# A change to a kernel

A Trainium2 kernel in raw Bass for eight cores. Each change is traced through the code before it is run; then its result is given, and at the end why.

## The inputs

From the reference program:

~~~python
kernel_name = 'mk_seq_preln_d1_jaxref_1024_f5beac'
def setup_inputs(seed: int = 0):
    np.random.seed(seed)
    _w = jnp.asarray
    def _L0_attn_setup():
        import jax, jax.numpy as jnp
        import numpy as np
        HEADS = 16
        key = jax.random.key(seed)
        k0, k1, k2, k3 = jax.random.split(key, 4)
        B, S, E, D = (4, 2048, 1024, 64)
        return {'x': jax.random.normal(k0, (B, S, E), dtype=jnp.float32), 'Wq': jax.random.normal(k1, (E, D), dtype=jnp.float32) * E ** (-0.5), 'Wk': jax.random.normal(k2, (E, D), dtype=jnp.float32) * E ** (-0.5), 'Wv': jax.random.normal(k3, (E, D), dtype=jnp.float32) * E ** (-0.5)}
    _L0_attn_in = _L0_attn_setup()
    def _L0_ffn_setup():
        import jax, jax.numpy as jnp
        import numpy as np
        DIM = 1024
        def _reference_tuple_inner(x, W_r, W_k, W_v, mu_r, mu_k):
            B, T, C = x.shape
            x_prev = jnp.concatenate([jnp.zeros((B, 1, C), x.dtype), x[:, :-1, :]], axis=1)
            xr = mu_r * x + (1.0 - mu_r) * x_prev
            xk = mu_k * x + (1.0 - mu_k) * x_prev
            r = jax.nn.sigmoid(jnp.einsum('btc,dc->btd', xr, W_r))
            k = jnp.einsum('btc,dc->btd', xk, W_k)
            k_act = jnp.square(jax.nn.relu(k))
            out = r * jnp.einsum('btc,dc->btd', k_act, W_v)
            new_state = x[:, -1, :]
            return (out, new_state)
        key = jax.random.key(seed)
        ks = jax.random.split(key, 6)
        B, T, C = (8, 2048, DIM)
        x = jax.random.normal(ks[0], (B, T, C), dtype=jnp.float32)
        s = 1.0 / np.sqrt(C)
        W_r = jax.random.uniform(ks[1], (C, C), jnp.float32, -s, s)
        W_k = jax.random.uniform(ks[2], (C, C), jnp.float32, -s, s)
        W_v = jax.random.uniform(ks[3], (C, C), jnp.float32, -s, s)
        mu_r = jax.random.uniform(ks[4], (C,), jnp.float32)
        mu_k = jax.random.uniform(ks[5], (C,), jnp.float32)
        return {'x': x, 'W_r': W_r, 'W_k': W_k, 'W_v': W_v, 'mu_r': mu_r, 'mu_k': mu_k}
    _L0_ffn_in = _L0_ffn_setup()
    _d = {
        "L0_attn_x": _L0_attn_in["x"],
        "L0_attn_Wq": _L0_attn_in["Wq"],
        "L0_attn_Wk": _L0_attn_in["Wk"],
        "L0_attn_Wv": _L0_attn_in["Wv"],
        "L0_ffn_W_r": _L0_ffn_in["W_r"],
        "L0_ffn_W_k": _L0_ffn_in["W_k"],
        "L0_ffn_W_v": _L0_ffn_in["W_v"],
        "L0_ffn_mu_r": _L0_ffn_in["mu_r"],
        "L0_ffn_mu_k": _L0_ffn_in["mu_k"],
    }
    _x0 = _d["L0_attn_x"]
    _d["L0_attn_x"] = jax.random.normal(jax.random.fold_in(jax.random.key(seed), 1), (4, 4096, 1024), dtype=_x0.dtype)
    del _x0
    return _d
~~~

## The kernel

This version passes the check below. Parts that the changes do not touch are left out, as marked.

~~~python
import numpy as np
from contextlib import ExitStack
import concourse.bass as bass
import concourse.mybir as mybir
from concourse.bass_utils import run_bass_kernel_spmd
F32 = mybir.dt.float32
BF16 = mybir.dt.bfloat16
AF = mybir.ActivationFunctionType
ALU = mybir.AluOpType
AX = mybir.AxisListType
S = 4096
C = 1024
D = 64
CT = 8
KT = 32
TT = 32
TOWN = 16
EPS = 1e-5
RC = 1.0 / C
NPT = 16
NA = 8
NF2 = 20
NB = 64
FBLK = [1, 2, 3, 0]
LN2SEQ = [3] + list(range(4, 16)) + [0, 1, 2]
LN2OUT = list(range(16))
_PROGRAM_CACHE = {}
# ... lines 28 to 55 left out
def build_program():
    nc = bass.Bass("TRN2", target_bir_lowering=False)
    x_in = nc.dram_tensor("x_in", [S, C], F32, kind="ExternalInput").ap()
    wqk_in = nc.dram_tensor("wqk_in", [128, 8 * 128], F32, kind="ExternalInput").ap()
    wv_in = nc.dram_tensor("wv_in", [128, 8 * D], F32, kind="ExternalInput").ap()
    wr_in = nc.dram_tensor("wr_in", [128, 8 * C], F32, kind="ExternalInput").ap()
    wk_in = nc.dram_tensor("wk_in", [128, 8 * C], F32, kind="ExternalInput").ap()
    wv2_in = nc.dram_tensor("wv2_in", [128, 8 * C], F32, kind="ExternalInput").ap()
    mu_in = nc.dram_tensor("mu_in", [128, 16], F32, kind="ExternalInput").ap()
    xh_in = nc.dram_tensor("xh_in", [128, 8], F32, kind="ExternalInput").ap()
    hmask_in = nc.dram_tensor("hmask_in", [128, 1], F32, kind="ExternalInput").ap()
    idsw_in = nc.dram_tensor("idsw_in", [128, 256], F32, kind="ExternalInput").ap()
    y_out = nc.dram_tensor("y_out", [2048, C], F32, kind="ExternalOutput").ap()
    groups = unit_order()
    units = [u for g in groups for u in g]
    NU = len(units)
# ... lines 72 to 78 left out
    for n, g in enumerate(groups):
        for u in g:
            e_ = len(ell_col)
            if u == g[0]:
                g_first[e_] = n
            k_ = pieces.get(u[0], 0)
            ell_col.append(8 * u[0] + k_)
            pieces[u[0]] = k_ + 1
            last_unit[u[0]] = e_
            if u[1] == 3072:
                halo_unit[u[0]] = e_
            cnt += 2 if u[2] == 1024 else 1
            ps_after.append(cnt)
    f_of = [u % 2 if u < NF2 else (u - NF2 + 2) % 3 for u in range(NU)]
    f_prev = [max([p for p in range(u) if f_of[p] == f_of[u]], default=-1) for u in range(NU)]
    out_after = {}
    out_pos = {}
    for u in range(NB, NU):
        ready = [k for k in range(KT) if k not in out_pos and last_unit[k] + 4 <= u]
        if ready and (u - NB) % 2 == 0:
            kt = min([k for k in ready if k >= 16], default=ready[0])
            out_after[u] = kt
# ... lines 101 to 107 left out
    with ctx:
        idsw = e(nc.sbuf_tensor("idsw", [128, 256], BF16))
        mu = e(nc.sbuf_tensor("mu", [128, 16], F32))
        hmask = e(nc.sbuf_tensor("hmask", [128, 1], F32))
        xh = e(nc.sbuf_tensor("xh", [128, 8], F32))
        onesf = e(nc.sbuf_tensor("onesf", [128, 128], F32))
        mhalf = e(nc.sbuf_tensor("mhalf", [128, 2], F32))
        dumb = e(nc.sbuf_tensor("dumb", [128, 4], F32))
        bnst = e(nc.sbuf_tensor("bnst", [128, 4, 12], F32))
        ag = e(nc.sbuf_tensor("ag", [128, TT, 2], F32))
        nmean = e(nc.sbuf_tensor("nmean", [128, TT], F32))
        vpe = e(nc.sbuf_tensor("vpe", [128, TT], F32))
        rstd = e(nc.sbuf_tensor("rstd", [128, TT], F32))
        so = e(nc.sbuf_tensor("so", [128, TOWN], F32))
        sp = e(nc.sbuf_tensor("sp", [128, TOWN], F32))
        nmean2 = e(nc.sbuf_tensor("nmean2", [128, TOWN], F32))
        vpe2 = e(nc.sbuf_tensor("vpe2", [128, TOWN], F32))
        rstd2 = e(nc.sbuf_tensor("rstd2", [128, TOWN], F32))
        nmr2 = e(nc.sbuf_tensor("nmr2", [128, TOWN], F32))
        negm = e(nc.sbuf_tensor("negm", [128, KT], F32))
        ellp = e(nc.sbuf_tensor("ellp", [128, KT * 8], F32))
        ell = e(nc.sbuf_tensor("ell", [128, KT], F32))
        rell = e(nc.sbuf_tensor("rell", [128, KT], F32))
        hx = e(nc.sbuf_tensor("hx", [128, 16], F32))
        hs = e(nc.sbuf_tensor("hs", [128, 8], F32))
        hz = e(nc.sbuf_tensor("hz", [128, 8], F32))
        junkL = e(nc.sbuf_tensor("junkL", [128, 3, 1024 + KT], BF16))
        vs = e(nc.sbuf_tensor("vs", [128, KT * D], BF16))
        def opens(cms):
            return [cm.__enter__() for cm in cms]
        def closes(cms):
            for cm in reversed(cms):
                cm.__exit__(None, None, None)
        wqk_cm = [nc.sbuf_tensor("wqk", [128, 8, 128], BF16),
                  nc.sbuf_tensor("wv", [128, 8, D], BF16)]
        wqk, wv = opens(wqk_cm)
        closes(wqk_cm)
        xf_cm = [nc.sbuf_tensor("xf", [128, TOWN, D], F32)]
        xf, = [e(cm) for cm in xf_cm]
        p0_cm = [nc.sbuf_tensor("P0", [128, 16, 2048], BF16)]
        P0, = opens(p0_cm)
        closes(p0_cm)
        x1_cm = [nc.sbuf_tensor("x1", [128, TOWN, C], F32)]
        x1, = [e(cm) for cm in x1_cm]
        r1a_cm = [nc.sbuf_tensor("xst", [128, 8, C], F32),
                  nc.sbuf_tensor("zst", [128, 8, C], BF16),
                  nc.sbuf_tensor("zT", [128, 2, 8, 1024], BF16)]
        xst, zst, zT = opens(r1a_cm)
        closes(r1a_cm)
        r1b_cm = [nc.sbuf_tensor("wr", [128, 8, C], BF16),
                  nc.sbuf_tensor("wk", [128, 8, C], BF16),
                  nc.sbuf_tensor("wv2", [128, 8, C], BF16),
                  nc.sbuf_tensor("z1T", [128, 8, 1040], BF16)]
        wr, wk, wv2, z1T = [e(cm) for cm in r1b_cm]
        fold_cm = [nc.sbuf_tensor("fold", [128, 896], F32)]
        fold, = opens(fold_cm)
        closes(fold_cm)
        r1c_cm = [nc.sbuf_tensor("xr", [128, 8, 512], BF16),
                  nc.sbuf_tensor("z1", [128, 2, C], BF16),
                  nc.sbuf_tensor("z1k", [128, C], BF16),
                  nc.sbuf_tensor("fill1", [128, 448], F32)]
        xr, z1, z1k, _f1 = [e(cm) for cm in r1c_cm]
        r2a_cm = [nc.sbuf_tensor("qk1", [128, S], BF16),
                  nc.sbuf_tensor("qk2", [128, S], BF16),
                  nc.sbuf_tensor("Prot", [128, 4, 2048], BF16),
                  nc.sbuf_tensor("junk", [128, 3, 1024], BF16),
                  nc.sbuf_tensor("vT", [128, 2, 512], BF16),
                  nc.sbuf_tensor("v_sb", [128, 4, 2, 4, D], BF16)]
        qk1, qk2, Prot, junk, vT, v_sb = opens(r2a_cm)
        closes(r2a_cm)
        r2b_cm = [nc.sbuf_tensor("dxk", [128, 2, 8, 512], BF16),
                  nc.sbuf_tensor("rr", [128, 4, C], BF16),
                  nc.sbuf_tensor("ka", [128, 8, 512], BF16),
                  nc.sbuf_tensor("tmp", [128, C], F32),
                  nc.sbuf_tensor("out_tok", [128, TOWN, D], F32),
                  nc.sbuf_tensor("rl", [128, 2, 1024], BF16)]
# ... lines 184 to 186 left out
        F = [e(nc.psum_tensor(f"F{i}", [128, 1024], F32)) for i in range(2)]
        tx_cm = [nc.psum_tensor(f"tx{i}", [128, 8, 128], BF16) for i in range(2)]
        tx = opens(tx_cm)
        closes(tx_cm)
        F.append(e(nc.psum_tensor("F2", [128, 1024], F32)))
        tb_cm = [nc.psum_tensor(f"tb{i}", [128, 8, 128], BF16) for i in range(2)]
        tb = opens(tb_cm)
        closes(tb_cm)
        tf_cm = [nc.psum_tensor(f"tf{i}", [128, 512], F32) for i in range(2)]
        tf = opens(tf_cm)
        closes(tf_cm)
        acc = e(nc.psum_tensor("acc", [128, TOWN, D], F32))
        sem = lambda name: e(nc.semaphore(name))
        D_ID = sem("D_ID")
        D_WQK = sem("D_WQK")
        D_WV = sem("D_WV")
        D_C = sem("D_C")
        D_X = [sem(f"D_X{s}") for s in range(8)]
        D_ZT = [sem(f"D_ZT{s}") for s in range(8)]
        D_R = [sem(f"D_R{t}") for t in range(TOWN)]
        D_WR = sem("D_WR")
        D_WK = sem("D_WK")
        D_WV2 = sem("D_WV2")
        D_T2 = [sem(f"D_T2{i}") for i in range(2)]
        D_Y = sem("D_Y")
        V_C = sem("V_C")
        V_ST = sem("V_ST")
        G_ST = sem("G_ST")
        G_Z = sem("G_Z")
        P_T = sem("P_T")
        A_T = sem("A_T")
        V_T = sem("V_T")
        P_QK = sem("P_QK")
        V_QK = sem("V_QK")
        P_SW = sem("P_SW")
        V_SW = sem("V_SW")
        P_V = sem("P_V")
        V_V = sem("V_V")
        P_VT = sem("P_VT")
        V_VT = sem("V_VT")
        P_MX = sem("P_MX")
        V_MX = sem("V_MX")
        P_S = sem("P_S")
        A_EXP = sem("A_EXP")
        V_VS = sem("V_VS")
        P_O = sem("P_O")
        A_TOK = sem("A_TOK")
        G_XF = sem("G_XF")
        V_X1 = sem("V_X1")
        V_ST2 = sem("V_ST2")
        R_ST2 = sem("R_ST2")
        V_NM = sem("V_NM")
        A_SD = sem("A_SD")
        A_Z1 = sem("A_Z1")
        P_T2 = sem("P_T2")
        V_T2 = sem("V_T2")
        A_T2 = sem("A_T2")
        G_C0 = sem("G_C0")
        V_D = sem("V_D")
        V_XR = sem("V_XR")
        V_XK = sem("V_XK")
        P_R = sem("P_R")
        A_SIG = sem("A_SIG")
        P_K = sem("P_K")
        A_RL = sem("A_RL")
        A_KA = sem("A_KA")
        P_F = sem("P_F")
        V_TMP = sem("V_TMP")
        V_Y = sem("V_Y")
        P_H = sem("P_H")
        V_H = sem("V_H")
        G_H = sem("G_H")
        block = e(nc.Block())
        def own_p(kt):
            return P0[:, kt, :] if kt < 16 else Prot[:, kt % 4, :]
        zt_n = lambda i: 16 * ((i - NPT) // 8 + 1)
        def vkt(kt):
            return v_sb[:, kt // 8, (kt // 4) % 2, kt % 4, :]
        c_blk = lambda q: 16 + 512 * (FBLK[q] % 2)
        xr_n = lambda q, j: 8 + j if q == 0 else 2 * q + 10 + j // 2
        xk_n = lambda q: 8 + q
        LN2GRP = [(3, 10), (10, 16), (0, 3)]
        ln2_grp = lambda t_: 0 if 3 <= t_ < 10 else 1 if t_ >= 10 else 2
        x1_n = lambda q, j: 2 + 4 * q + j
        NP2 = 3
        X1SEQ = [1, 0, 2, 3, 4]
        vx1_n = lambda s: (X1SEQ.index(s) if s < 5 else s) + 1
        FSEQ = []
        for q in range(4):
            FSEQ += [("R", q, j) for j in range(1 if q else 0, 4 if q < 3 else 3)]
            FSEQ += [("K", q, k_) for k_ in range(4)]
            FSEQ += [("R", q + 1, 0) if q < 3 else ("R", 3, 3)]
            FSEQ += [("V", q, j) for j in range(4)]
        f_at = {p: i for i, p in enumerate(FSEQ)}
        f_unit = lambda *p: F[f_at[p] % 3]
        t2_n = lambda s: 16 * ((s - NP2) // 2 + 1)
        @block.sync
        def _(sy):
            def load_x(i):
                if i >= 8:
                    sy.wait_ge(G_Z, i - 7)
                sy.dma_start(out=xst[:, i % 8, :],
                             in_=x_in[i * 128:(i + 1) * 128, :]).then_inc(D_X[i % 8], 16)
            def turn_z(i):
                sc = i // 8
                sy.wait_ge(G_Z, i + 1)
                if i % 8 == 0:
                    sy.wait_ge(P_QK, 2 * (sc - 2) + 2)
                    sy.wait_ge(P_V, 2 * (sc - 2) + 2)
                sy.dma_start_transpose(
                    out=zT[:, sc % 2, :, (i % 8) * 128:(i % 8 + 1) * 128],
                    in_=zst[:, i % 8, :]).then_inc(D_ZT[i % 8], 16)
            for i in range(24):
                load_x(i)
            turn_z(16)
            turn_z(17)
            load_x(24)
            load_x(25)
            for i in range(18, 24):
                turn_z(i)
            for i in range(26, TT):
                load_x(i)
            sy.dma_start(out=mu[:, :], in_=mu_in).then_inc(D_C, 16)
            sy.dma_start(out=hmask[:, :], in_=hmask_in).then_inc(D_C, 16)
            sy.dma_start(out=xh[:, :], in_=xh_in).then_inc(D_C, 16)
            for i in range(24, TT):
                turn_z(i)
            for t_ in range(TOWN):
                sy.wait_ge(P_O, out_pos[t_] + 1)
                sy.dma_start(out=x1[:, t_, :],
# ... lines 317 to 322 left out
            for q in range(4):
                if q < 3:
                    for j in range(4):
                        s = x1_n(q + 1, j) - 1
                        t_ = LN2SEQ[s] if s < 16 else 3
                        c0 = 16 + 128 * (t_ % 8)
                        if s < 16:
                            sy.wait_ge(A_Z1, s + 1)
                        else:
                            sy.wait_ge(D_T2[s % 2], t2_n(s - 2))
                        if q >= 1:
                            sy.wait_ge(V_XK, xk_n(q - 1))
                        sy.dma_start_transpose(
                            out=z1T[:, :, c0:c0 + 128],
                            in_=z1[:, s % 2, :] if s < 16 else z1k[:, :]
                            ).then_inc(D_T2[s % 2], 16)
                for j in range(4):
                    t_ = 4 * FBLK[q] + j
                    for h in range(2 if 4 * q + j == 15 else 1):
                        cs = slice(512 * h, 512 * h + 512) if 4 * q + j == 15 else slice(0, C)
                        sy.wait_ge(V_Y, 4 * q + j + 1 + h)
                        sy.dma_start(out=y_out[t_ * 128:(t_ + 1) * 128, cs],
                                     in_=x1[:, t_, cs]).then_inc(D_Y, 16)
            sy.wait_ge(D_Y, 16 * (TOWN + 1))
        @block.gpsimd
        def _(g):
# ... lines 349 to 353 left out
            def scale(a, w, n):
                g.wait_ge(V_ST, 3 * (a + w))
                g.tensor_scalar(nmean[:, a:a + w], ag[:, a:a + w, 0], -1.0, None,
                                ALU.mult).then_inc(G_ST, 1)
                g.tensor_scalar(vpe[:, a:a + w], ag[:, a:a + w, 1], EPS, None,
                                ALU.add).then_inc(G_ST, 1)
                g.wait_ge(G_ST, 3 * n + 2)
                g.tensor_tensor(rstd[:, a:a + w], vpe[:, a:a + w],
                                bass.AP(mhalf, 0, [[2, 128], [0, w]]),
                                ALU.pow).then_inc(G_ST, 1)
                g.wait_ge(G_ST, 3 * n + 3)
            def apply(i):
                if NPT <= i - 8:
                    g.wait_ge(D_ZT[i % 8], zt_n(i - 8))
                elif i >= 8:
                    g.wait_ge(P_T, i - 7)
                g.tensor_scalar(zst[:, i % 8, :], xst[:, i % 8, :],
                                nmean[:, i:i + 1], rstd[:, i:i + 1],
                                ALU.add, ALU.mult).then_inc(G_Z, 1)
# ... lines 373 to 382 left out
            g.dma_start(out=wr[:, :, :].rearrange("p a b -> p (a b)"),
                        in_=wr_in).then_inc(D_WR, 16)
            for t_ in range(TOWN):
                g.wait_ge(D_R[t_], 16)
                n = 4 * t_
                g.tensor_tensor(fold[:, 0:512], x1[:, t_, 0:512], x1[:, t_, 512:1024],
                                ALU.add).then_inc(G_XF, 1)
                g.wait_ge(G_XF, n + 1)
                g.tensor_tensor(fold[:, 512:768], fold[:, 0:256], fold[:, 256:512],
                                ALU.add).then_inc(G_XF, 1)
                g.wait_ge(G_XF, n + 2)
                g.tensor_tensor(fold[:, 768:896], fold[:, 512:640], fold[:, 640:768],
                                ALU.add).then_inc(G_XF, 1)
                g.wait_ge(G_XF, n + 3)
                g.tensor_tensor(xf[:, t_, :], fold[:, 768:832], fold[:, 832:896],
                                ALU.add).then_inc(G_XF, 1)
                if t_ == 4:
                    g.dma_start(out=wk[:, :, :].rearrange("p a b -> p (a b)"),
                                in_=wk_in).then_inc(D_WK, 16)
                if t_ == 8:
                    g.dma_start(out=wv2[:, :, :].rearrange("p a b -> p (a b)"),
                                in_=wv2_in).then_inc(D_WV2, 16)
            for i in (1, 2):
                a, b = LN2GRP[i]
                g.wait_ge(V_ST2, 7 * i + 6)
                g.wait_ge(R_ST2, i)
                g.tensor_tensor(rstd2[:, a:b], vpe2[:, a:b],
                                bass.AP(mhalf, 0, [[2, 128], [0, b - a]]),
                                ALU.pow).then_inc(R_ST2, 1)
# ... lines 412 to 417 left out
        def _(v):
# ... lines 419 to 421 left out
            def stats_a(i):
                v.wait_ge(D_X[i % 8], 16 * (i // 8 + 1))
                v.bn_stats(bnst[:, i % 4, 0:6], xst[:, i % 8, 0:512]).then_inc(V_ST, 1)
            def stats_b(i):
                v.bn_stats(bnst[:, i % 4, 6:12], xst[:, i % 8, 512:1024]).then_inc(V_ST, 1)
                v.wait_ge(V_ST, 3 * i + 2)
                v.bn_aggr(ag[:, i, :], bnst[:, i % 4, :]).then_inc(V_ST, 1)
            def stats(i):
                stats_a(i)
                stats_b(i)
            def t_evac(i):
                v.wait_ge(P_T, i + 1)
                v.tensor_copy(zT[:, i // 8, :, (i % 8) * 128:(i % 8 + 1) * 128],
                              tx[i % 2][:, :, :]).then_inc(V_T, 1)
            def qk_evac(n):
                v.wait_ge(P_QK, n + 1)
                v.tensor_copy(qk1[:, n * 512:(n + 1) * 512], tf[0][:, :]).then_inc(V_QK, 1)
            def sw_evac(n):
                v.wait_ge(P_SW, n + 1)
                v.tensor_copy(qk2[:, n * 512:(n + 1) * 512], tf[1][:, :]).then_inc(V_SW, 1)
            def v_evac(sc):
                v.wait_ge(P_V, 2 * sc + 2)
                v.tensor_copy(vT[:, sc % 2, :], tf[1][:, :]).then_inc(V_V, 1)
            def vt_evac(sc):
                v.wait_ge(P_VT, sc + 1)
                v.tensor_copy(v_sb[:, sc, :, :, :],
                              tb[1][:, 0:4, :].rearrange("p m (h d) -> p h m d", d=D)
                              ).then_inc(V_VT, 1)
            def mx(n):
                v.wait_ge(P_MX, n + 1)
                v.reduce_max(negm[:, 4 * n:4 * n + 4],
                             tf[0][:, :].rearrange("p (a b) -> p a b", b=128),
                             axis=AX.X, negate=True).then_inc(V_MX, 1)
# ... lines 455 to 524 left out
            for kt in range(KT):
# ... lines 526 to 531 left out
                v.tensor_scalar(vs[:, kt * D:(kt + 1) * D], vkt(kt),
                                rell[:, kt:kt + 1], None, ALU.mult).then_inc(V_VS, 1)
            def ln2_x1(s):
                t_ = LN2SEQ[s]
                v.wait_ge(D_R[t_], 16)
                v.wait_ge(G_XF, 4 * t_ + 4)
                v.tensor_tensor(
                    x1[:, t_, :], x1[:, t_, :],
                    bass.AP(out_tok, t_ * D, [[TOWN * D, 128], [0, 16], [1, D]]),
                    ALU.add).then_inc(V_X1, 1)
            def ln2_stats(i):
                a, b = LN2GRP[i]
                n = 7 * i
                o = out_tok[:, a:b, :]
                w = w8[:, 0:b - a, :]
                od = od8[:, 0:b - a, :]
                v.reduce_sum(so[:, a:b], o, axis=AX.X).then_inc(V_ST2, 1)
                if i:
                    v.wait_ge(V_ST2, n)
                v.scalar_tensor_tensor(w, xf[:, a:b, :], 0.125, o,
                                       ALU.mult, ALU.add).then_inc(V_ST2, 1)
                v.wait_ge(V_ST2, n + 1)
                v.scalar_tensor_tensor(od, bass.AP(so, a, [[TOWN, 128], [1, b - a], [0, D]]),
                                       -1.0 / D, o, ALU.mult, ALU.add).then_inc(V_ST2, 1)
                v.wait_ge(V_ST2, n + 3)
                v.tensor_tensor(w, w, od, ALU.mult).then_inc(V_ST2, 1)
                v.wait_ge(V_ST2, n + 4)
                v.reduce_sum(sp[:, a:b], w, axis=AX.X).then_inc(V_ST2, 1)
                v.wait_ge(V_ST2, n + 5)
                v.scalar_tensor_tensor(vpe2[:, a:b], sp[:, a:b], 1.0 / D, vpe[:, a:b],
                                       ALU.mult, ALU.add).then_inc(V_ST2, 1)
                v.scalar_tensor_tensor(nmean2[:, a:b], so[:, a:b], -1.0 / D, ag[:, a:b, 0],
                                       ALU.mult, ALU.subtract).then_inc(V_ST2, 1)
            def ln2_shift(i):
                a, b = LN2GRP[i]
                if i == 0:
                    v.wait_ge(A_SD, 1)
                    v.reciprocal(rstd2[:, a:b], vpe2[:, a:b]).then_inc(R_ST2, 1)
                v.wait_ge(V_ST2, 7 * i + 7)
                v.wait_ge(R_ST2, i + 1)
                v.tensor_tensor(nmr2[:, a:b], nmean2[:, a:b], rstd2[:, a:b],
                                ALU.mult).then_inc(V_NM, 1)
            def mix_d(c0, w, o, q, n_d):
                v.tensor_tensor(dxk[:, q % 2, :, o:o + w], z1T[:, :, c0:c0 + w],
                                z1T[:, :, c0 - 1:c0 + w - 1], ALU.subtract).then_inc(V_D, 1)
                v.wait_ge(V_D, n_d)
            def mix_r(c0, w, o, q):
                for ct in range(CT):
                    ins = v.scalar_tensor_tensor(
                        xr[:, ct, o:o + w], dxk[:, q % 2, ct, o:o + w], mu[:, ct:ct + 1],
                        z1T[:, ct, c0 - 1:c0 + w - 1], ALU.mult, ALU.add)
                    if ct == CT - 1 or q == 0 and o == 0:
                        ins.then_inc(V_XR, 1)
            def mix_k(q):
                c0 = c_blk(q)
                v.wait_ge(V_XR, xr_n(q, 3))
                for ct in range(CT):
                    ins = v.scalar_tensor_tensor(
                        dxk[:, q % 2, ct, :], dxk[:, q % 2, ct, :], mu[:, 8 + ct:9 + ct],
                        z1T[:, ct, c0 - 1:c0 + 511], ALU.mult, ALU.add)
                    if ct == CT - 1 or q == 0:
                        ins.then_inc(V_XK, 1)
            v.wait_ge(A_TOK, 2)
            v.wait_ge(G_XF, 4 * TOWN)
            ln2_stats(0)
            ln2_x1(X1SEQ[0])
            ln2_shift(0)
            ln2_x1(X1SEQ[1])
            v.wait_ge(P_H, 2)
            v.tensor_copy(hs[:, 7:8], F[0][:, 0:1]).then_inc(V_H, 1)
            ln2_x1(X1SEQ[2])
            ln2_x1(X1SEQ[3])
            v.wait_ge(P_T2, 2)
            v.tensor_copy(z1T[:, :, c_blk(0) - 1:c_blk(0)],
                          tx[0][:, :, 127:128]).then_inc(V_T2, 1)
            v.wait_ge(D_C, 48)
            v.wait_ge(A_T2, 1)
            v.wait_ge(V_T2, 1)
            mix_d(c_blk(0), 128, 0, 0, 1)
            mix_r(c_blk(0), 128, 0, 0)
            ln2_x1(X1SEQ[4])
            v.wait_ge(A_T2, 2)
            mix_d(c_blk(0) + 128, 128, 128, 0, 2)
            mix_r(c_blk(0) + 128, 128, 128, 0)
            v.wait_ge(D_T2[1], t2_n(3))
            mix_d(c_blk(0) + 256, 128, 256, 0, 3)
            mix_r(c_blk(0) + 256, 128, 256, 0)
            v.wait_ge(D_T2[0], t2_n(4))
            mix_d(c_blk(0) + 384, 128, 384, 0, 4)
            mix_r(c_blk(0) + 384, 128, 384, 0)
            for q in range(4):
                mix_k(q)
                if q == 1:
                    v.wait_ge(P_H, 3)
                    v.wait_ge(V_H, 3)
                    v.reduce_sum(hs[:, 0:2],
                                 tf[1][:, 0:16].rearrange("p (a b) -> p a b", b=8),
                                 axis=AX.X).then_inc(V_H, 1)
                    v.wait_ge(V_H, 4)
                    v.tensor_scalar(hs[:, 5:7], hs[:, 0:2], RC, None,
                                    ALU.mult).then_inc(V_H, 1)
                    v.wait_ge(V_H, 5)
                    v.tensor_tensor(hs[:, 2:3], hs[:, 5:6], hs[:, 5:6],
                                    ALU.mult).then_inc(V_H, 1)
                    v.wait_ge(V_H, 6)
                    v.scalar_tensor_tensor(hs[:, 3:4], hs[:, 6:7], EPS, hs[:, 2:3],
                                           ALU.add, ALU.subtract).then_inc(V_H, 1)
                if q == 0:
                    v.wait_ge(V_H, 1)
                    v.tensor_scalar(hx[:, 0:8], xh[:, :], hs[:, 7:8], None,
                                    ALU.add).then_inc(V_H, 1)
                    v.wait_ge(V_H, 2)
                    v.tensor_tensor(hx[:, 8:16], hx[:, 0:8], hx[:, 0:8],
                                    ALU.mult).then_inc(V_H, 1)
                    ln2_x1(5)
                    ln2_x1(6)
                    v.wait_ge(A_TOK, 3)
                    ln2_stats(1)
                    ln2_x1(7)
                    ln2_shift(1)
                    ln2_x1(8)
                    ln2_stats(2)
                    ln2_shift(2)
                if q == 1:
                    for s in range(9, 13):
                        ln2_x1(s)
                if q == 2:
                    for s in range(13, 16):
                        ln2_x1(s)
                    v.wait_ge(G_H, 1)
                    v.tensor_scalar(hz[:, :], hx[:, 0:8], hs[:, 5:6], hs[:, 4:5],
                                    ALU.subtract, ALU.mult).then_inc(V_H, 1)
                    v.wait_ge(V_H, 8)
                    v.tensor_scalar(z1T[:, :, 15], hz[:, :], hmask[:, 0:1], None,
                                    ALU.mult).then_inc(V_H, 1)
                    v.wait_ge(V_H, 9)
                if q < 3:
                    if q == 0:
                        v.wait_ge(G_C0, 1)
                    if q >= 1:
                        v.wait_ge(P_K, 4 * q)
                    for h in range(2):
                        c0 = c_blk(q + 1) + 256 * h
                        for s in (x1_n(q + 1, 2 * h) - 1, x1_n(q + 1, 2 * h + 1) - 1):
                            v.wait_ge(D_T2[s % 2], t2_n(s))
                        mix_d(c0, 256, 256 * h, q + 1, 5 + 2 * q + h)
                        v.wait_ge(P_R, 4 * q + 2 * h + 2)
                        mix_r(c0, 256, 256 * h, q + 1)
                for j in range(4):
                    t_ = 4 * FBLK[q] + j
                    v.wait_ge(P_F, 4 * q + j + 1)
                    v.wait_ge(A_SIG, 4 * q + j + 1)
                    if q or j:
                        v.wait_ge(V_Y, 4 * q + j)
                    if 4 * q + j < 15:
                        v.tensor_tensor(tmp[:, :], f_unit("V", q, j)[:, :], rr[:, j, :],
                                        ALU.mult).then_inc(V_TMP, 1)
                        v.wait_ge(V_TMP, 4 * q + j + 1)
                        v.tensor_tensor(x1[:, t_, :], x1[:, t_, :], tmp[:, :],
                                        ALU.add).then_inc(V_Y, 1)
                    else:
                        for h in range(2):
                            cs = slice(512 * h, 512 * h + 512)
                            v.wait_ge(P_F, 16 + h)
                            v.tensor_tensor(tmp[:, cs], f_unit("V", q, j)[:, cs], rr[:, j, cs],
                                            ALU.mult).then_inc(V_TMP, 1)
# ... lines 698 to 701 left out
        def _(t):
            ident = idsw[:, 0:128]
            swap = idsw[:, 128:256]
            def T(i):
                t.wait_ge(G_Z, i + 1)
                if i - 2 >= NA:
                    t.wait_ge(V_T, i - 1 - NA)
                elif i >= 2:
                    t.wait_ge(A_T, i - 1)
                for ct in range(CT):
                    ins = t.transpose(tx[i % 2][:, ct, :],
                                      zst[:, i % 8, ct * 128:(ct + 1) * 128], ident)
                ins.then_inc(P_T, 1)
            def QK(n):
# ... lines 716 to 719 left out
                elif n < 4:
                    t.wait_ge(V_T, 4 * n + 4 - NA)
                else:
                    for i in range(4 * n, 4 * n + 4):
                        t.wait_ge(D_ZT[i % 8], zt_n(i))
# ... lines 725 to 732 left out
            def SW(n):
                t.wait_ge(V_QK, n + 1)
                if n % 2:
                    t.wait_ge(V_SW, n)
                elif n:
                    t.wait_ge(V_VT, n // 2)
                t.matmul(tf[1][:, :], swap, qk1[:, n * 512:(n + 1) * 512],
                         start=True, stop=True, skip_group_check=True).then_inc(P_SW, 1)
            def MX(n):
                h = slice(64, 128) if n else slice(0, 64)
                kk, qq = (qk1, qk2) if n else (qk2, qk1)
                t.wait_ge(V_QK, n + 1)
                if n == 0:
                    t.wait_ge(V_SW, 1)
                for a in range(4):
                    kt = 4 * n + a
                    ins = t.matmul(tf[0][:, a * 128:(a + 1) * 128],
                                   kk[h, kt * 128:(kt + 1) * 128], qq[h, 0:512:4],
                                   start=True, stop=True, skip_group_check=True,
                                   tile_position=(64 if n else 0, 0))
                ins.then_inc(P_MX, 1)
            def VP(sc):
                if sc == 0:
                    t.wait_ge(D_WV, 16)
                t.wait_ge(V_SW, 2 * sc + 2)
                for ct in range(CT):
                    for h in range(2):
                        ins = t.matmul(tf[1][64 * h:64 * h + 64, :], wv[:, ct, :],
                                       zT[:, sc % 2, ct, h * 512:(h + 1) * 512],
                                       start=(ct == 0), stop=(ct == CT - 1),
                                       skip_group_check=True, tile_position=(0, 64 * h))
                        if ct == CT - 1:
                            ins.then_inc(P_V, 1)
            def VT(sc):
                t.wait_ge(V_V, sc + 1)
                for m in range(4):
                    ins = t.transpose(tb[1][:, m, :],
                                      vT[:, sc % 2, m * 128:(m + 1) * 128], ident)
                ins.then_inc(P_VT, 1)
# ... lines 772 to 787 left out
            def out_mm(kt):
                t.wait_ge(V_VS, 3 * kt + 3)
                for i, t_ in enumerate(LN2OUT):
                    ins = t.matmul(acc[:, t_, :], own_p(kt)[:, t_ * 128:(t_ + 1) * 128],
                                   vs[:, kt * D:(kt + 1) * D],
                                   start=(kt == out_seq[0] and i % 8 == 0), stop=(kt == KT - 1),
                                   skip_group_check=True)
                    if i == 15 or kt == KT - 1 and i == 7:
                        ins.then_inc(P_O, 1)
            begun = 0
            def scores(n):
                nonlocal begun
                for _ in range(n):
                    fill(begun)
                    begun += 1
# ... lines 803 to 897 left out
            def T2(s, n, to):
                t.wait_ge(A_Z1, n)
                for ct in range(CT):
                    src = (z1k[:, ct * 128:(ct + 1) * 128] if s == 0
                           else z1[:, s % 2, ct * 128:(ct + 1) * 128])
                    ins = t.transpose(to[:, ct, :], src, ident)
                ins.then_inc(P_T2, 1)
            def f_free(*p):
                if f_at[p] >= 3:
                    kind, q, i = FSEQ[f_at[p] - 3]
                    if kind == "R":
                        t.wait_ge(A_SIG, 4 * q + i + 1)
                    elif kind == "K":
                        t.wait_ge(A_RL, 4 * q + i + 1)
                    else:
                        t.wait_ge(V_TMP, 4 * q + i + 1)
            def R(q, j):
                if q == 0 and j == 0:
                    t.wait_ge(D_WR, 16)
                    t.wait_ge(V_H, 1)
                else:
                    t.wait_ge(V_XR, xr_n(q, j))
                f_free("R", q, j)
                f = f_unit("R", q, j)
                for ct in range(CT):
                    if q == 0 and j == 0:
                        t.wait_ge(V_XR, ct + 1)
                    for hh in range(2):
                        ins = t.matmul(f[:, hh * 512:(hh + 1) * 512],
                                       xr[:, ct, j * 128:(j + 1) * 128],
                                       wr[:, ct, hh * 512:(hh + 1) * 512],
                                       start=(ct == 0), stop=(ct == CT - 1),
                                       skip_group_check=True)
                ins.then_inc(P_R, 1)
            def K(q, k_):
                if q == 0 and k_ == 0:
                    t.wait_ge(D_WK, 16)
                else:
                    t.wait_ge(V_XK, xk_n(q) if q else 8)
                f_free("K", q, k_)
                f = f_unit("K", q, k_)
                for dd in range(2):
                    dt = 2 * k_ + dd
                    for ct in range(CT):
                        if q == 0 and k_ == 0 and dd == 0:
                            t.wait_ge(V_XK, ct + 1)
                        ins = t.matmul(f[:, dd * 512:(dd + 1) * 512],
                                       wk[:, ct, dt * 128:(dt + 1) * 128],
                                       dxk[:, q % 2, ct, :],
                                       start=(ct == 0), stop=(ct == CT - 1),
                                       skip_group_check=True)
                ins.then_inc(P_K, 1)
            def V(q, j):
                if j == 0:
                    t.wait_ge(A_KA, 4 * q + 4)
                    if q == 0:
                        t.wait_ge(D_WV2, 16)
                f_free("V", q, j)
                f = f_unit("V", q, j)
                last = 4 * q + j == 15
                for i in range(16):
                    dt, hh = (i % 8, i // 8) if last else (i // 2, i % 2)
                    ins = t.matmul(f[:, hh * 512:(hh + 1) * 512],
                                   ka[:, dt, j * 128:(j + 1) * 128],
                                   wv2[:, dt, hh * 512:(hh + 1) * 512],
                                   start=(dt == 0), stop=(dt == CT - 1),
                                   skip_group_check=True)
                    if i == 15 or last and i == 7:
                        ins.then_inc(P_F, 1)
            def warm(n):
                for i in range(n):
                    t.matmul(F[1][:, 0:512], ident, qk2[:, 0:512], start=True, stop=True,
                             skip_group_check=True)
            warm(11)
            T2(1, 1, tx[1])
            warm(1)
            T2(0, 2, tx[0])
            warm(2)
            t.wait_ge(A_TOK, 3)
            T2(2, 3, tb[0])
            warm(1)
            for j in range(4):
                R(0, j)
            for q in range(4):
                for k_ in range(4):
                    K(q, k_)
                if q < 3:
                    R(q + 1, 0)
                else:
                    R(3, 3)
                for j in range(4):
                    V(q, j)
                if q == 0:
                    t.wait_ge(V_C, 2)
                    t.wait_ge(V_H, 3)
                    t.matmul(tf[1][:, 0:16], onesf[:, :], hx[:, :], start=True, stop=True,
                             skip_group_check=True).then_inc(P_H, 1)
                if q < 3:
                    R(q + 1, 1)
                    R(q + 1, 2)
                if q < 2:
                    R(q + 1, 3)
        @block.scalar
        def _(sc):
            sc.wait_ge(V_C, 3)
            sc.activation(dumb[:, 1:2], dumb[:, 0:1], AF.Exp)
            def t_evac(i):
                sc.wait_ge(P_T, i + 1)
                sc.activation(zT[:, i // 8, :, (i % 8) * 128:(i % 8 + 1) * 128],
                              tx[i % 2][:, :, :], AF.Copy).then_inc(A_T, 1)
            def exps(u_):
                kt, i0, w = units[u_]
                if u_ in g_first:
                    sc.wait_ge(V_MX, g_first[u_] + 1)
                if i0 == 0 and kt >= 20:
                    sc.wait_ge(P_O, out_pos[kt - 4] + 1)
                if i0 < 2048:
                    dst = own_p(kt)[:, i0:i0 + w]
                elif i0 == 2048:
                    dst = junk[:, u_ % 3, :]
                else:
                    dst = junkL[:, u_ % 3, 31 - kt:31 - kt + 1024]
                sc.wait_ge(P_S, ps_after[u_])
                sc.activation(dst, F[f_of[u_]][:, 0:w], AF.Exp, bias=negm[:, kt:kt + 1],
                              accum_out=ellp[:, ell_col[u_]:ell_col[u_] + 1]
                              ).then_inc(A_EXP, 1)
            for i in range(NA):
                t_evac(i)
            for u_ in range(NU):
                exps(u_)
            sc.activation(dumb[:, 2:3], dumb[:, 0:1], AF.Sqrt)
            sc.wait_ge(P_O, KT)
            sc.activation(out_tok[:, 3:8, :], acc[:, 3:8, :], AF.Copy).then_inc(A_TOK, 1)
            sc.wait_ge(P_O, KT + 1)
            sc.activation(out_tok[:, 8:16, :], acc[:, 8:16, :], AF.Copy).then_inc(A_TOK, 1)
            sc.activation(out_tok[:, 0:3, :], acc[:, 0:3, :], AF.Copy).then_inc(A_TOK, 1)
            def ln2_apply(s):
                t_ = LN2SEQ[s]
                sc.wait_ge(V_X1, vx1_n(s))
                sc.wait_ge(V_NM, ln2_grp(t_) + 1)
                if s == 3:
                    sc.wait_ge(P_T2, 1)
                elif s == 4:
                    sc.wait_ge(P_T2, 3)
                elif s > 4:
                    sc.wait_ge(D_T2[s % 2], t2_n(s - 2))
                sc.activation(z1k[:, :] if s == 0 else z1[:, s % 2, :], x1[:, t_, :],
                              AF.Identity,
                              bias=nmr2[:, t_:t_ + 1],
                              scale=rstd2[:, t_:t_ + 1]).then_inc(A_Z1, 1)
            def sig(q, j):
                sc.wait_ge(P_R, 4 * q + j + 1)
                if q >= 1:
                    sc.wait_ge(V_TMP, 4 * (q - 1) + j + 1)
                sc.activation(rr[:, j, :], f_unit("R", q, j)[:, :], AF.Sigmoid).then_inc(A_SIG, 1)
            def relu_sq(q, k_):
                sc.wait_ge(P_K, 4 * q + k_ + 1)
                sc.activation(rl[:, k_ % 2, :], f_unit("K", q, k_)[:, :], AF.Relu).then_inc(A_RL, 1)
                if q >= 1 and k_ == 0:
                    sc.wait_ge(P_F, 4 * q)
                sc.wait_ge(A_RL, 4 * q + k_ + 1)
                sc.activation(ka[:, 2 * k_:2 * k_ + 2, :].rearrange("p a b -> p (a b)"),
                              rl[:, k_ % 2, :], AF.Square).then_inc(A_KA, 1)
            sc.wait_ge(V_ST2, 6)
            sc.activation(vpe2[:, 3:10], vpe2[:, 3:10], AF.Sqrt).then_inc(A_SD, 1)
            ln2_apply(1)
            ln2_apply(0)
            sc.wait_ge(P_T2, 1)
            sc.activation(z1T[:, :, c_blk(0):c_blk(0) + 128], tx[1][:, :, :],
                          AF.Copy).then_inc(A_T2, 1)
            ln2_apply(2)
            ln2_apply(3)
            sc.wait_ge(P_T2, 3)
            sc.activation(z1T[:, :, c_blk(0) + 128:c_blk(0) + 256], tb[0][:, :, :],
                          AF.Copy).then_inc(A_T2, 1)
            ln2_apply(4)
            for j in range(4):
                sig(0, j)
            for q in range(4):
                nx = [x1_n(q + 1, j) - 1 for j in range(4)] if q < 3 else []
                if nx:
                    ln2_apply(nx[0])
                relu_sq(q, 0)
                if nx:
                    ln2_apply(nx[1])
                relu_sq(q, 1)
                if nx:
                    ln2_apply(nx[2])
                relu_sq(q, 2)
                if nx and nx[3] < 16:
                    ln2_apply(nx[3])
                relu_sq(q, 3)
                if q < 3:
                    sig(q + 1, 0)
                    sig(q + 1, 1)
                    sig(q + 1, 2)
                if q < 2:
                    sig(q + 1, 3)
            sig(3, 3)
    return nc
def kernel(L0_attn_x, L0_attn_Wq, L0_attn_Wk, L0_attn_Wv,
           L0_ffn_W_r, L0_ffn_W_k, L0_ffn_W_v, L0_ffn_mu_r, L0_ffn_mu_k):
    x = np.ascontiguousarray(np.asarray(L0_attn_x, dtype=np.float32))
    Wq = np.asarray(L0_attn_Wq, dtype=np.float32)
    Wk = np.asarray(L0_attn_Wk, dtype=np.float32)
    Wv = np.asarray(L0_attn_Wv, dtype=np.float32)
    Wr = np.asarray(L0_ffn_W_r, dtype=np.float32)
    Wkf = np.asarray(L0_ffn_W_k, dtype=np.float32)
    Wvf = np.asarray(L0_ffn_W_v, dtype=np.float32)
    mur = np.asarray(L0_ffn_mu_r, dtype=np.float32)
    muk = np.asarray(L0_ffn_mu_k, dtype=np.float32)
    def rows(w):
        n = w.shape[1]
        return np.ascontiguousarray(w.reshape(8, 128, n).transpose(1, 0, 2).reshape(128, 8 * n))
    wqk = rows(np.concatenate([Wq, Wk], axis=1))
    wv = rows(Wv)
    wr, wk, wv2 = rows(Wr.T), rows(Wkf.T), rows(Wvf.T)
    mu_sb = np.ascontiguousarray(
        np.concatenate([mur.reshape(8, 128).T, muk.reshape(8, 128).T], axis=1))
    ident = np.eye(128, dtype=np.float32)
    idsw = np.ascontiguousarray(np.concatenate([ident, np.roll(ident, 64, axis=1)], axis=1))
    if "nc" not in _PROGRAM_CACHE:
        _PROGRAM_CACHE["nc"] = build_program()
    nc = _PROGRAM_CACHE["nc"]
    in_maps = []
    for c in range(8):
        b, h = c // 2, c % 2
        own = x[b, h * 2048:(h + 1) * 2048]
        other = x[b, (1 - h) * 2048:(2 - h) * 2048]
        xp = np.ascontiguousarray(np.concatenate([own, other], axis=0))
        in_maps.append({
            "x_in": xp,
            "wqk_in": wqk, "wv_in": wv,
            "wr_in": wr, "wk_in": wk, "wv2_in": wv2,
            "mu_in": mu_sb,
            "xh_in": np.ascontiguousarray(xp[S - 1].reshape(8, 128).T),
            "hmask_in": np.full((128, 1), float(h), dtype=np.float32),
            "idsw_in": idsw,
        })
    res = run_bass_kernel_spmd(nc, in_maps, core_ids=list(range(8)))
    y = np.empty((4, S, C), dtype=np.float32)
    for c in range(8):
        b, h = c // 2, c % 2
        y[b, h * 2048:(h + 1) * 2048] = np.asarray(res.results[c]["y_out"])
    return y
~~~

## The check

Each version is built for the chip and then run in the instruction-level simulator with its race detector on. The run must end, and the outputs must be finite and agree with the reference within bounds. A version can fail by a data race, a semaphore race, a deadlock, NaN or inf, wrong values, a read of memory that it has not written, or a refusal by the build. The simulator fills memory that was never written with NaN and refuses most reads of bytes that still belong to an earlier tile.

## Change 1, to the kernel above

~~~diff
--- before.py
+++ after.py
@@ -265,18 +265,15 @@
         c_blk = lambda q: 16 + 512 * (FBLK[q] % 2)
         xr_n = lambda q, j: 8 + j if q == 0 else 2 * q + 10 + j // 2
         xk_n = lambda q: 8 + q
-        LN2GRP = [(3, 10), (10, 16), (0, 3)]
-        ln2_grp = lambda t_: 0 if 3 <= t_ < 10 else 1 if t_ >= 10 else 2
+        LN2GRP = [(3, 8), (8, 16), (0, 3)]
+        ln2_grp = lambda t_: 0 if 3 <= t_ < 8 else 1 if t_ >= 8 else 2
         x1_n = lambda q, j: 2 + 4 * q + j
         NP2 = 3
         X1SEQ = [1, 0, 2, 3, 4]
         vx1_n = lambda s: (X1SEQ.index(s) if s < 5 else s) + 1
         FSEQ = []
         for q in range(4):
-            FSEQ += [("R", q, j) for j in range(1 if q else 0, 4 if q < 3 else 3)]
-            FSEQ += [("K", q, k_) for k_ in range(4)]
-            FSEQ += [("R", q + 1, 0) if q < 3 else ("R", 3, 3)]
-            FSEQ += [("V", q, j) for j in range(4)]
+            FSEQ += [(kind, q, i) for kind in "RKV" for i in range(4)]
         f_at = {p: i for i, p in enumerate(FSEQ)}
         f_unit = lambda *p: F[f_at[p] % 3]
         t2_n = lambda s: 16 * ((s - NP2) // 2 + 1)
@@ -591,8 +588,8 @@
                         z1T[:, ct, c0 - 1:c0 + 511], ALU.mult, ALU.add)
                     if ct == CT - 1 or q == 0:
                         ins.then_inc(V_XK, 1)
-            v.wait_ge(A_TOK, 2)
-            v.wait_ge(G_XF, 4 * TOWN)
+            v.wait_ge(A_TOK, 1)
+            v.wait_ge(G_XF, 4 * 8)
             ln2_stats(0)
             ln2_x1(X1SEQ[0])
             ln2_shift(0)
@@ -609,10 +606,10 @@
             v.wait_ge(V_T2, 1)
             mix_d(c_blk(0), 128, 0, 0, 1)
             mix_r(c_blk(0), 128, 0, 0)
-            ln2_x1(X1SEQ[4])
             v.wait_ge(A_T2, 2)
             mix_d(c_blk(0) + 128, 128, 128, 0, 2)
             mix_r(c_blk(0) + 128, 128, 128, 0)
+            ln2_x1(X1SEQ[4])
             v.wait_ge(D_T2[1], t2_n(3))
             mix_d(c_blk(0) + 256, 128, 256, 0, 3)
             mix_r(c_blk(0) + 256, 128, 256, 0)
@@ -643,12 +640,13 @@
                     v.wait_ge(V_H, 2)
                     v.tensor_tensor(hx[:, 8:16], hx[:, 0:8], hx[:, 0:8],
                                     ALU.mult).then_inc(V_H, 1)
+                    v.wait_ge(A_TOK, 3)
+                    v.wait_ge(G_XF, 4 * TOWN)
+                    ln2_stats(1)
                     ln2_x1(5)
                     ln2_x1(6)
-                    v.wait_ge(A_TOK, 3)
-                    ln2_stats(1)
+                    ln2_shift(1)
                     ln2_x1(7)
-                    ln2_shift(1)
                     ln2_x1(8)
                     ln2_stats(2)
                     ln2_shift(2)
@@ -948,15 +946,15 @@
                                        skip_group_check=True)
                 ins.then_inc(P_K, 1)
             def V(q, j):
-                if j == 0:
-                    t.wait_ge(A_KA, 4 * q + 4)
-                    if q == 0:
-                        t.wait_ge(D_WV2, 16)
+                if q == 0 and j == 0:
+                    t.wait_ge(D_WV2, 16)
                 f_free("V", q, j)
                 f = f_unit("V", q, j)
                 last = 4 * q + j == 15
                 for i in range(16):
                     dt, hh = (i % 8, i // 8) if last else (i // 2, i % 2)
+                    if j == 0 and i % 4 == 0:
+                        t.wait_ge(A_KA, 4 * q + dt // 2 + 1)
                     ins = t.matmul(f[:, hh * 512:(hh + 1) * 512],
                                    ka[:, dt, j * 128:(j + 1) * 128],
                                    wv2[:, dt, hh * 512:(hh + 1) * 512],
@@ -976,15 +974,11 @@
             t.wait_ge(A_TOK, 3)
             T2(2, 3, tb[0])
             warm(1)
-            for j in range(4):
-                R(0, j)
             for q in range(4):
+                for j in range(4):
+                    R(q, j)
                 for k_ in range(4):
                     K(q, k_)
-                if q < 3:
-                    R(q + 1, 0)
-                else:
-                    R(3, 3)
                 for j in range(4):
                     V(q, j)
                 if q == 0:
@@ -992,11 +986,6 @@
                     t.wait_ge(V_H, 3)
                     t.matmul(tf[1][:, 0:16], onesf[:, :], hx[:, :], start=True, stop=True,
                              skip_group_check=True).then_inc(P_H, 1)
-                if q < 3:
-                    R(q + 1, 1)
-                    R(q + 1, 2)
-                if q < 2:
-                    R(q + 1, 3)
         @block.scalar
         def _(sc):
             sc.wait_ge(V_C, 3)
@@ -1059,7 +1048,7 @@
                 sc.activation(ka[:, 2 * k_:2 * k_ + 2, :].rearrange("p a b -> p (a b)"),
                               rl[:, k_ % 2, :], AF.Square).then_inc(A_KA, 1)
             sc.wait_ge(V_ST2, 6)
-            sc.activation(vpe2[:, 3:10], vpe2[:, 3:10], AF.Sqrt).then_inc(A_SD, 1)
+            sc.activation(vpe2[:, 3:8], vpe2[:, 3:8], AF.Sqrt).then_inc(A_SD, 1)
             ln2_apply(1)
             ln2_apply(0)
             sc.wait_ge(P_T2, 1)
@@ -1071,9 +1060,9 @@
             sc.activation(z1T[:, :, c_blk(0) + 128:c_blk(0) + 256], tb[0][:, :, :],
                           AF.Copy).then_inc(A_T2, 1)
             ln2_apply(4)
-            for j in range(4):
-                sig(0, j)
             for q in range(4):
+                for j in range(4):
+                    sig(q, j)
                 nx = [x1_n(q + 1, j) - 1 for j in range(4)] if q < 3 else []
                 if nx:
                     ln2_apply(nx[0])
@@ -1087,13 +1076,6 @@
                 if nx and nx[3] < 16:
                     ln2_apply(nx[3])
                 relu_sq(q, 3)
-                if q < 3:
-                    sig(q + 1, 0)
-                    sig(q + 1, 1)
-                    sig(q + 1, 2)
-                if q < 2:
-                    sig(q + 1, 3)
-            sig(3, 3)
     return nc
 def kernel(L0_attn_x, L0_attn_Wq, L0_attn_Wk, L0_attn_Wv,
            L0_ffn_W_r, L0_ffn_W_k, L0_ffn_W_v, L0_ffn_mu_r, L0_ffn_mu_k):
~~~

### Trace

1. Hunks in diff order.
 - `LN2GRP`/`ln2_grp`: the groups become tiles 3..7, 8..15 and 0..2. They touch `w8`, `od8`, `so`, `sp`, `vpe2`, `nmean2`, `rstd2`, `nmr2`.
 - `FSEQ`: each q is R×4, K×4, V×4, over units F0..F2.
 - DVE start: `A_TOK` 2 becomes 1, and `G_XF` 64 becomes 32.
 - `ln2_x1(X1SEQ[4])` moves behind the second mix.
 - DVE q == 0: `A_TOK` 3 and a new `G_XF` 64 come before `ln2_stats(1)`; `ln2_shift(1)` moves up.
 - PE `V`: the `A_KA` waits are split per pair of dt.
 - PE main loop: plain R, K, V order; the look-ahead R calls go.
 - ACT: `Sqrt` on `vpe2[:, 3:8]`; `sig` goes to the head of each q.

2. Groups. `LN2SEQ` gives s=0..4 → tiles 3..7, s=5..12 → 8..15, s=13..15 → 0..2. Group 0 therefore holds exactly the five tiles of `X1SEQ`. Group 1 is 8 wide, where the widest used to be 7. `w8[:, 0:b - a, :]` needs 8 rows; the declarations of `w8` and `od8` are left out, and only the names suggest 8. `V_ST2` still advances by 7 per group: ACT's wait for 6 covers the `vpe2` write, and GpSimd's waits for 13 and 20 cover groups 1 and 2.

3. Does `A_TOK >= 1` cover `ln2_stats(0)`? ACT's first copy fills `out_tok[:, 3:8, :]` after `P_O >= KT`, which the last `out_mm` reaches at i == 7, when acc tiles 0..7 are final. The group reads `out_tok[:, 3:8, :]` and nothing more. ACT's next two copies write tiles 8..15 and 0..2, which are disjoint. This closes.

4. `G_XF >= 32` means four folds for each of tiles 0..7, so `xf[:, 3:8]` is complete. `ln2_x1` also waits `4 * t_ + 4`, at most 32 for tile 7. The direct reads are covered.

5. What else did the old `G_XF >= 64` order? GpSimd's tile loop writes `fold` for t_ = 0..15. `fold` is opened and closed at once: `fold, = opens(fold_cm)`, `closes(fold_cm)`. The next allocation is `xr, z1, z1k, _f1 = [e(cm) for cm in r1c_cm]`, so `xr` starts at `fold`'s address. `fold` is 896 × 4 = 3584 bytes. `xr` is 8 × 512 × 2 = 8192 bytes, 1024 per ct. Thus `xr[:, 0..2, :]` and half of `xr[:, 3, :]` are `fold`'s bytes. z1 starts past 8192 and is clear.

6. First writer of `xr`: `mix_r(c_blk(0), 128, 0, 0)` writes `xr[:, ct, 0:128]` for ct = 0..7; ct 0 is bytes 0..255, inside `fold[:, 0:64]`. Before the change DVE had waited for `G_XF` 64, so every fold was finished. Now, up to this point, DVE has waited for `G_XF` at most 32. The new `v.wait_ge(G_XF, 4 * TOWN)` stands inside `if q == 0:` after `mix_k(0)`, behind all four mixes that fill `xr`.

7. Does another chain reach the folds of tiles 8..15? From `A_TOK` 1 on, the printed waits before the first `mix_r`, besides `G_XF` and DVE's own `V_ST2`, `R_ST2` and `V_D`, are `A_TOK` 1, `A_SD`, `P_H` 2, `P_T2` 2, `D_C` 48, `A_T2` 1, `V_T2` 1 and the `D_R` of tiles 3..6.
 - `A_T2` 1 needs `P_T2` 1, then `A_Z1` 1, then `V_X1` and `V_NM` of group 0. None needs a later fold.
 - `P_T2` 2 needs `A_Z1` 2, the same chain.
 - `R_ST2` 1 for group 0 comes from DVE's own `reciprocal`, not from GpSimd.
 - `D_C` is raised by the sync queue's DMAs.
 - `P_H` 1 and 2 are raised in left-out PE lines; no printed line ties them to `G_XF`.
 
 So GpSimd may still be on `fold` for t_ = 8..15, after `D_R[t_]`, while DVE writes `xr`. The engines are independent processors ordered only by semaphores, as the Trainium skill's architecture page states. The bytes can clash both ways: a fold sum overwritten by `xr` would spoil `xf`, and a late fold would spoil `xr` before `R(0, j)` reads it.

8. Moved `ln2_x1(X1SEQ[4])`: DVE waits `A_T2` 2 first. ACT raises that before `ln2_apply(4)`, the only ACT call that needs `V_X1` 5. `ln2_apply(2)` and `(3)` need 3 and 4, already done. There is no cycle.

9. F units. Index 12q + position modulo 3 gives R: 0,1,2,0; K: 1,2,0,1; V: 2,0,1,2. `R(1,0)` at index 12 waits for index 9, `V(0,1)`, through `V_TMP` 2. `K(q,0)` waits `A_SIG` 4q+2, `V(q,0)` waits `A_RL` 4q+2, and `V(q,3)` waits `V_TMP` 4q+1. `P_R`, `A_SIG` and `A_RL` rise in the same order on both sides. F2 reuses the banks of tx0 and tx1: `R(0,2)` waits `V_XR` 10, which follows DVE's `A_T2` and `V_T2` waits. This closes.

10. Split `A_KA`: at j == 0, i = 0,4,8,12 give dt 0,2,4,6 and waits 4q+1..4q+4. Each `relu_sq` k fills ka rows 2k and 2k+1. Overwriting ka waits `P_F` 4q, that is, V(q-1,3) is done. This closes.

11. Deadlock test at q = 0→1: DVE's `mix_d` for q+1 = 1 needs s = 5..8, which ACT applies after `sig(0, 0..3)`, which need only R(0), and for s = 6..8 also after `relu_sq(0, 0..2)`, which need K(0) and so `mix_k(0)`, issued by DVE before that `mix_d`. At q = 1, `sig(1, j)` needs `V_TMP` 1..4 and `V_XR` 12, 13, all issued by DVE inside q = 0. At q = 3, `sig(3,3)` needs `V_TMP` 12, from q = 2. `mix_r(q+1)` still waits `P_R` 4q+2 and 4q+4 before it overwrites xr. No cycle appears.

12. Transposes into `z1T` column 527 while `mix_k(2)` reads it: s = 16 waits for the transpose of s = 14, which waits for `ln2_apply(14)` after `relu_sq(2, 0)`, hence `K(2,0)`, hence `V_XK` 10. It is ordered.

13. Weighing: the reordered FFN, the `A_KA` split and the groups hold. The relaxed `G_XF` wait leaves GpSimd's `fold` accesses for tiles 8..15 unordered with DVE's first `xr` writes, in the same SBUF bytes. Wrong values could follow, but the unordered pair is met first by the race detector. The remaining doubt is the left-out `P_H` lines. The forecast is a data race.

Verdict before the run: it fails with a data race (chance of passing: 6 in 100).

### Result

The version failed with a data race.

~~~text
RaceCondition: Single-core race (core 0)
WRITE(xr) without proper synchronization with prior op READ(fold) which is Pool instruction #152, but this WRITE is only synchronized with Pool instructions through #121.
Prior Instruction I-538 :  PL TensorTensor out=[dt.float32@fold_set+512:[[896, 128], [1, 256]]] in=[dt.float32@fold_set:[[896, 128], [1, 256]], dt.float32@fold_set+256:[[896, 128], [1, 256]]] op=AluOpType.add  update:S[G_XF]++1
Current Instruction I-1030 : DVE TensorScalarPtr out=[dt.bfloat16@xr_set:[[4096, 128], [1, 128]]] in=[dt.bfloat16@dxk_set:[[8192, 128], [1, 128]], dt.float32@mu_set:[[16, 128], [1, 1]], dt.bfloat16@z1T_set+527:[[8320, 128], [1, 128]]] op0=AluOpType.mult reverse0=False op1=AluOpType.add reverse1=False apply_transpose=False is_tensor_scalar_addr=False is_scalar_tensor_tensor=True is_tensor_tensor_scan=False negate_second_output=False  update:S[V_XR]++1
~~~

## Trying a fix

Steps 5 to 7 found this: DVE's I-1030 writes `xr` while Pool's I-538 (#152) may still read `fold`; DVE's relaxed `G_XF` wait orders it only through #121. The full count must precede the first `mix_r`, so moving the later wait there preserves the early group 0.

~~~diff
--- before.py
+++ after.py
@@ -606,4 +606,5 @@
             v.wait_ge(V_T2, 1)
             mix_d(c_blk(0), 128, 0, 0, 1)
+            v.wait_ge(G_XF, 4 * TOWN)
             mix_r(c_blk(0), 128, 0, 0)
             v.wait_ge(A_T2, 2)
@@ -642,5 +643,4 @@
                                     ALU.mult).then_inc(V_H, 1)
                     v.wait_ge(A_TOK, 3)
-                    v.wait_ge(G_XF, 4 * TOWN)
                     ln2_stats(1)
                     ln2_x1(5)
~~~

Count 64 is reached only after the last fold, so every `xr` write follows all accesses to `fold`, and `ln2_stats(1)` stays covered by the earlier wait. The printed fold loop needs only `D_R`, hence `P_O`, and nothing from the mixes, so no cycle appears. The remaining risk is a second fault hidden in the reordered FFN or in the left-out declarations of `w8` and `od8`; the printed counts hold, so a pass is likely. Chance of passing: 87 in 100.

The patched version passed the check.

The run confirms that waiting for all 64 `G_XF` increments before the first `mix_r` removes the race and causes no deadlock; the patched version was not run on a chip. The patch cures the fault. Group 0's statistics, its shift and the first `mix_d` stay ahead of the full wait. What it gives up is overlap of the first `mix_r`, and the DVE work behind it, with the later folds. No single hunk was tested alone.

## Why change 1 failed

The deciding rule: a wait also protects memory that a later buffer reuses, so relaxing it to what its direct reader needs can leave that buffer's first writer unordered. It comes from the code's aliasing and the Trainium skill's architecture page: engines run in parallel, ordered by semaphores. Before the change, the full wait ahead of `ln2_stats(0)` protected these bytes. A chip has the same hazard, depending on timing; not run.

The trace in hindsight. The forecast was right, by the real cause. Steps 5 to 7 decided it. Step 7 left `P_H` open because its lines are left out; the message settles that, since the detector found no later Pool ordering through it. Step 2's eight rows of `w8` and `od8` rested on their names; the patched version keeps the eight-wide group and passes, so the build and the simulator accept it. Steps 8 to 12 found no cycle or second race, and the patched version keeps those edits and passes.

To carry over. When a semaphore wait is relaxed to the count its direct reader needs, list the buffers allocated over memory that the remaining increments still guard, and check that each first writer is ordered after the last old access.
